# A change to a kernel

A Trainium2 kernel in raw Bass. Each change is traced through the code before it is run; then its result is given, and at the end why.

## The inputs

The reference program's inputs, by name, type and shape:

~~~text
x: float32 [4, 1024, 1024]
ctx_2048: float32 [4, 1024, 1024]
L0_attn_w_qkv: float32 [3072, 1024]
L0_attn_w_proj: float32 [1024, 1024]
L0_attn_b_proj: float32 [1024]
L0_xattn_w: float32 [1024]
L0_xattn_u: float32 [1024]
L0_ffn_w_r: float32 [1024]
L0_ffn_b_r: float32 []
L0_ffn_w1: float32 [1024, 4096]
L0_ffn_b1: float32 [4096]
L0_ffn_w2: float32 [4096, 1024]
L0_ffn_b2: float32 [1024]
~~~

## The kernel

This version passes the check below. Parts that the changes do not touch are left out, as marked.

~~~python
from contextlib import ExitStack
import concourse.bass as bass
from concourse import mybir
F32 = mybir.dt.float32
F32R = mybir.dt.float32r
I32 = mybir.dt.int32
ACT = mybir.ActivationFunctionType
ALU = mybir.AluOpType
ds = bass.ds
P = 128
B, T, C = 4, 1024, 1024
KT = C // P
TT = T // P
HALF = 512
HEAD = 32
DF = 4 * C
# ... lines 17 to 30 left out
    def sem(self, name):
        return self.ctx.enter_context(self.nc.semaphore(f"{self.tag}_{name}"))
def hold(engine, sem, value, spare):
    engine.wait_ge(sem, value)
    engine.sem_inc(spare, 1)
def product3(pe, out, w_hi, w_lo, x_hi, x_lo, start, stop):
    pe.matmul(out, w_hi, x_hi, start=start, stop=False)
    pe.matmul(out, w_hi, x_lo, start=False, stop=False)
    return pe.matmul(out, w_lo, x_hi, start=False, stop=stop)
def attention_phase(nc, x, w_kvq, w_p, b_p, consts_mask, ident_in, x1_dram, kT_dram):
    with ExitStack() as ctx:
        m = Tools(nc, ctx, "att")
        x_tok = m.sb("x_tok", [P, 2, C])
        xn = m.sb("xn", [P, 2, C])
        act_hi = m.sb("act_hi", [P, KT, T], F32R)
        act_lo = m.sb("act_lo", [P, KT, T], F32R)
        w_raw = m.sb("w_raw", [P, 2, 2048])
        w_hi = m.sb("w_hi", [P, 2, 2048], F32R)
        w_lo = m.sb("w_lo", [P, 2, 2048], F32R)
        kvb_hi = m.sb("kvb_hi", [P, KT, 256], F32R)
        kvb_lo = m.sb("kvb_lo", [P, KT, 256], F32R)
        kvb = m.sb("kvb", [P, 256])
        kT = m.sb("kT", [P, 2, KT, P])
        bias = m.sb("bias", [P, C])
        mask = m.sb("mask", [P, P])
        ident = m.sb("ident", [P, P])
# ... lines 57 to 61 left out
        with ExitStack() as kv_only:
            k = Tools(nc, kv_only, "attk")
            kv_hi = k.sb("kv_hi", [P, TT, 258], F32R)
            kv_lo = k.sb("kv_lo", [P, TT, 258], F32R)
        q_hi = m.sb("q_hi", [P, 2, HALF], F32R)
        q_lo = m.sb("q_lo", [P, 2, HALF], F32R)
        rden = m.sb("rden", [P, HALF])
        o = m.sb("o", [P, KT, T])
        pair = [m.ps(f"pair{i}", [P, 2, HALF]) for i in range(4)]
        const_in = m.sem("const_in")
        x_loaded = [m.sem(f"x_loaded{s}") for s in range(2)]
        stat_step, var_ready, rstd_ready = m.sem("stat_step"), m.sem("var_ready"), m.sem("rstd_ready")
        half_set = m.sem("half_set")
        xn_ready, tr_done = m.sem("xn_ready"), m.sem("tr_done")
        xt_hi, xt_lo = m.sem("xt_hi"), m.sem("xt_lo")
        raw_loaded = [m.sem(f"raw_loaded{s}") for s in range(2)]
        w_hi_ready, w_lo_ready = m.sem("w_hi_ready"), m.sem("w_lo_ready")
        kv_main, kv_hi_ready, kv_lo_ready = m.sem("kv_main"), m.sem("kv_hi_ready"), m.sem("kv_lo_ready")
        kv_free, vk_done = m.sem("kv_free"), m.sem("vk_done")
        ones_set = m.sem("ones_set")
        kvb_hi_ready, kvb_lo_ready = m.sem("kvb_hi_ready"), m.sem("kvb_lo_ready")
# ... lines 83 to 88 stand in the diff
        kt_evac = m.sem("kt_evac")
        kt_stored = [m.sem(f"kt_stored{s}") for s in range(2)]
        held = {e: m.sem(f"held_{e}") for e in ("sp", "act", "pool", "pe", "dve")}
        block = ctx.enter_context(nc.Block())
        def w_view(w, s):
            return w[:, s, :].rearrange("p (k n) -> p k n", k=KT)
        def o_view(w, s):
            return w[:, s, 0:KT * P].rearrange("p (k n) -> p k n", k=KT)
        @block.sync
        def _(sp):
            sp.dma_start(mask[:], consts_mask).then_inc(const_in, 16)
            sp.dma_start(ident[:], ident_in).then_inc(const_in, 16)
            sp.dma_start(bias[:], b_p.rearrange("(a n) -> a n", a=1).to_broadcast([P, C])).then_inc(const_in, 16)
            def load_weights(b, idx, s, src, row):
                sp.wait_ge(w_lo_ready, b * 16 + idx + 1)
                sp.dma_start(w_raw[:, s, :], src[ds(row * P, P), :]).then_inc(raw_loaded[s], 16)
# ... lines 105 to 116 stand in the diff
                    load_weights(b, s, s, w_kvq, s)
                with sp.Fori(1, TT // 2) as i:
                    for s in range(2):
                        load_x(b, i * 2 + s, i * 2 + s, s)
                for s in range(2):
                    load_x(b, 8 + s, s, s)
                with sp.Fori(1, 6) as i:
                    for s in range(2):
                        load_weights(b, i * 2 + s, s, w_kvq, i * 2 + s)
                with sp.Fori(0, 2) as i:
# ... lines 127 to 136 stand in the diff
            dve.wait_ge(xn_ready, n + 2)
            hold(dve, stat_step, n * 3 + 2, held["dve"])
            dve.bn_aggr(mv[:], stats[:]).then_inc(stat_step, 1)
            dve.wait_ge(stat_step, n * 3 + 3)
            dve.tensor_scalar(var_eps[:], mv[:, 1:2], LN_EPS, None, ALU.add).then_inc(var_ready, 1)
            dve.wait_ge(rstd_ready, n + 1)
            return dve.tensor_scalar(dst, src, mv[:, 0:1], rstd[:, 0:1], ALU.subtract, ALU.mult)
        @block.vector
        def _(dve):
            dve.sem_inc(xn_ready, 2)
            dve.sem_inc(xt_lo, 2)
            dve.sem_inc(kv_lo_ready, 4)
            dve.sem_inc(kvb_made, 4)
            dve.sem_inc(q_lo_ready, 4)
            dve.sem_inc(o_done, 2)
            dve.sem_inc(x1_ready, 2)
# ... lines 153 to 189 stand in the diff
                    dve.tensor_scalar(rden[:], pair[2 + u % 2][:, 1, :], ATT_EPS, None, ALU.add).then_inc(rden_step, 1)
                    dve.wait_ge(rden_step, (b * 16 + u) * 2 + 1)
                    dve.reciprocal(rden[:], rden[:]).then_inc(rden_step, 1)
                    dve.wait_ge(rden_step, (b * 16 + u) * 2 + 2)
                    dve.tensor_tensor(o[:, u // 2, u % 2 * HALF:u % 2 * HALF + HALF], pair[2 + u % 2][:, 0, :], rden[:],
                                      ALU.mult).then_inc(o_done, 1)
                for u in range(16):
                    dve.wait_ge(q_hi_ready, b * 16 + u + 1)
                    dve.scalar_tensor_tensor(q_lo[:, u % 2, :], pair[u % 4 // 2][:, u % 2, :], 0.0,
                                             q_hi[:, u % 2, :].bitcast(F32), ALU.max, ALU.subtract).then_inc(q_lo_ready, 1)
# ... lines 200 to 220 stand in the diff
            pool.memset(minus_half[:], -0.5).then_inc(half_set, 1)
            pool.wait_ge(half_set, 1)
            pool.wait_ge(const_in, 48)
            def low_weights(b, i, s):
                pool.wait_ge(w_hi_ready, b * 16 + i * 2 + s + 1)
                pool.tensor_tensor(w_lo[:, s, :], w_raw[:, s, :], w_hi[:, s, :].bitcast(F32),
                                   ALU.subtract).then_inc(w_lo_ready, 1)
            def inverse_deviation(n):
                pool.wait_ge(var_ready, n + 1)
                pool.tensor_tensor(rstd[:], var_eps[:], minus_half[:], ALU.pow).then_inc(rstd_ready, 1)
            with pool.Fori(0, B) as b:
                for s in range(2):
                    low_weights(b, 0, s)
                with pool.Fori(0, TT) as t:
                    inverse_deviation(b * 16 + t)
# ... lines 236 to 257 stand in the diff
                act.wait_ge(raw_loaded[s], b * 128 + i * 16 + 16)
                act.activation(w_hi[:, s, :], w_raw[:, s, :], ACT.Copy).then_inc(w_hi_ready, 1)
            with act.Fori(0, B) as b:
# ... lines 261 to 288 stand in the diff
                    act.activation(q_hi[:, u % 2, :], pair[u % 4 // 2][:, u % 2, :], ACT.Relu).then_inc(q_hi_ready, 1)
                    if u in (4, 8):
                        high_weights(b, 5, u // 4 - 1)
                with act.Fori(0, 2) as i:
                    for s in range(2):
# ... lines 294 to 314 stand in the diff
        def _(pe):
            pe.sem_inc(tr_done, 2)
            pe.sem_inc(kv_free, TT - 1)
            pe.sem_inc(nd_done, 2)
            pe.sem_inc(proj_done, 2)
# ... lines 320 to 356 stand in the diff
                    pe.wait_ge(o_done, b * 16 + u + 1)
                    for h in range(2):
                        mm = product3(pe, pair[2 + u % 2][:, h, :], kvb_hi[:, c, h * P:(h + 1) * P], kvb_lo[:, c, h * P:(h + 1) * P],
                                      q_hi[:, u % 2, :], q_lo[:, u % 2, :], True, True)
                    mm.then_inc(nd_done, 1)
                for u in range(16):
                    c, h = u // 2, u % 2
                    s = c // 2 % 2
                    if u % 4 == 0:
                        pe.wait_ge(w_lo_ready, b * 16 + 8 + c // 2 + 1 + 2)
                    pe.wait_ge(q_lo_ready, b * 16 + u + 1)
                    for k in range(KT):
                        mm = product3(pe, pair[u % 4 // 2][:, u % 2, :],
                                      w_view(w_hi, s)[:, k, c % 2 * P:c % 2 * P + P], w_view(w_lo, s)[:, k, c % 2 * P:c % 2 * P + P],
                                      act_hi[:, k, h * HALF:(h + 1) * HALF], act_lo[:, k, h * HALF:(h + 1) * HALF],
                                      k == 0, k == KT - 1)
                    mm.then_inc(q_main, 1)
                    if u == 0:
                        pe.wait_ge(kvb_lo_ready, b * 8 + 8 + 1)
# ... lines 376 to 401 stand in the diff
        k = m.sb("k", [P, 2, T])
        v = m.sb("v", [P, 2, T])
        top = m.sb("top", [P, T + 1])
        p = m.sb("p", [P, T + 1])
        q = m.sb("q", [P, T + 1])
        decay = m.sb("decay", [P, 2, T])
        new = m.sb("new", [P, 2, T])
        own = m.sb("own", [P, 2, T])
# ... lines 410 to 414 left out
        y_tok = m.sb("y_tok", [P, 2, TT, P])
        w_col = m.sb("w_col", [P, KT])
        u_col = m.sb("u_col", [P, KT])
        ident = m.sb("ident", [P, P])
        y_ps = [m.ps(f"y_ps{s}", [P, 2, HALF]) for s in range(2)]
# ... lines 420 to 428 left out
        held = {e: m.sem(f"held_{e}") for e in ("sp", "act", "pool", "pe", "dve")}
# ... lines 430 to 432 left out
        def _(sp):
            sp.dma_start(ident[:], ident_in).then_inc(const_in, 16)
            sp.dma_start(w_col[:], w_in).then_inc(const_in, 16)
            sp.dma_start(u_col[:], u_in).then_inc(const_in, 16)
            with sp.Fori(0, N // 2) as i:
                for s in range(2):
                    sp.wait_ge(y_ready, i * 2 + s + 1)
                    sp.dma_start(k[:, s, :], kT_dram[ds((i * 2 + s) * P, P), :]).then_inc(k_loaded[s], 16)
                    sp.dma_start(v[:, s, :], ctxT[ds((i * 2 + s) * P, P), :]).then_inc(k_loaded[s], 16)
        @block.gpsimd
        def _(pool):
            pool.sem_inc(logs_ready, 1)
            with pool.Fori(0, N // 2) as i:
                for s in range(2):
# ... lines 447 to 449 left out
                    pool.tensor_tensor(decay[:, s, :], top[:, 0:T], top[:, 1:T + 1], ALU.subtract).then_inc(logs_ready, 1)
                    pool.wait_ge(exps_ready, n * 3 + 3 + 1)
                    pool.wait_ge(y_ready, n + 1)
                    pool.tensor_tensor(own_v[:, s, :], own[:, s, :], v[:, s, :], ALU.mult).then_inc(own_v_ready, 1)
        @block.scalar
        def _(act):
            act.sem_inc(exps_ready, 1)
            act.sem_inc(y_evac, 1)
            for s in range(2):
                act.sem_inc(y_stored[s], 16)
            act.wait_ge(const_in, 48)
            with act.Fori(0, B) as b:
                for c in range(KT):
# ... lines 463 to 467 left out
                    act.activation(decay[:, s, :], decay[:, s, :], ACT.Exp, bias=w_col[:, c:c + 1]).then_inc(exps_ready, 1)
# ... lines 469 to 471 left out
                    act.activation(y_tok[:, s, :, :], y_ps[s][:].rearrange("p a (t c) -> p (a t) c", c=P),
                                   ACT.Copy).then_inc(y_evac, 1)
                    act.wait_ge(y_evac, n + 1 + 1)
                    act.dma_start(y_dram[ds(b * T, T), c * P:(c + 1) * P].rearrange("(t p) c -> p t c", p=P),
# ... lines 476 to 479 left out
        def _(dve):
            dve.sem_inc(y_ready, 2)
            dve.sem_inc(own_log, 1)
# ... lines 483 to 487 left out
            with dve.Fori(0, B) as b:
                for c in range(KT):
# ... lines 490 to 494 left out
                    dve.tensor_tensor_scan(top[:, 1:T + 1], w_col[:, c:c + 1].to_broadcast([P, T]), k[:, s, :],
                                           NO_PAST, ALU.add, ALU.max).then_inc(top_ready, 1)
                    dve.wait_ge(top_ready, n + 1)
                    dve.tensor_tensor(new[:, s, :], k[:, s, :], top[:, 1:T + 1], ALU.subtract).then_inc(own_log, 1)
                    dve.tensor_tensor(own[:, s, :], k[:, s, :], top[:, 0:T], ALU.subtract).then_inc(own_log, 1)
                    dve.wait_ge(own_log, n * 4 + 2 + 1)
                    dve.tensor_scalar(own[:, s, :], own[:, s, :], u_col[:, c:c + 1], R_CLAMP, ALU.add, ALU.min).then_inc(own_log, 2)
                    dve.wait_ge(exps_ready, n * 3 + 1 + 1)
                    dve.tensor_tensor(new_v[:], new[:, s, :], v[:, s, :], ALU.mult).then_inc(new_v_ready, 1)
                    dve.wait_ge(exps_ready, n * 3 + 2 + 1)
                    dve.wait_ge(new_v_ready, n + 1)
                    dve.tensor_tensor_scan(q[:, 1:T + 1], decay[:, s, :], new[:, s, :], 0.0, ALU.mult, ALU.add).then_inc(state_ready, 1)
                    dve.tensor_tensor_scan(p[:, 1:T + 1], decay[:, s, :], new_v[:], 0.0, ALU.mult, ALU.add).then_inc(state_ready, 1)
# ... lines 508 to 510 left out
                    dve.tensor_tensor(den[:], own[:, s, :], q[:, 0:T], ALU.add).then_inc(sum_ready, 1)
                    dve.wait_ge(own_v_ready, n + 1)
                    dve.tensor_tensor(num[:], own_v[:, s, :], p[:, 0:T], ALU.add).then_inc(sum_ready, 1)
# ... lines 514 to 520 left out
                    dve.tensor_tensor(y[:, s, :], num[:], den[:], ALU.mult).then_inc(y_ready, 1)
        @block.tensor
        def _(pe):
            pe.sem_inc(y_turned, 1)
            pe.wait_ge(const_in, 48)
            with pe.Fori(0, B) as b:
                for c in range(KT):
# ... lines 528 to 534 left out
                    for t in range(TT):
                        mm = pe.transpose(y_ps[s][:, t // 4, t % 4 * P:t % 4 * P + P], y[:, s, t * P:(t + 1) * P], ident[:])
                    mm.then_inc(y_turned, 1)
def select_phase(nc, x1_dram, y_dram, wr_in, br_in, tri_in, tok_in, score_dram, sel_dram, out):
    with ExitStack() as ctx:
        m = Tools(nc, ctx, "sel")
        x2 = m.sb("x2", [P, TT, C + 1])
        y = m.sb("y", [P, 2, C])
        xn = m.sb("xn", [P, C])
        w_r = m.sb("w_r", [P, C])
        b_r = m.sb("b_r", [P, 1])
        earlier = m.sb("earlier", [P, TT, T])
        tok = m.sb("tok", [P, TT])
        base = m.sb("base", [P, 1])
        tok_f = m.sb("tok_f", [P, TT])
        score = m.sb("score", [P, TT])
        row = m.sb("row", [P, T])
        scrap = m.sb("scrap", [P, T])
        above = m.sb("above", [P, TT])
        tied = m.sb("tied", [P, TT])
        rank = m.sb("rank", [P, TT])
        rank_i = m.sb("rank_i", [P, TT], I32)
# ... lines 557 to 562 left out
        x_loaded = [m.sem(f"x_loaded{s}") for s in range(2)]
# ... lines 564 to 568 left out
        held = {e: m.sem(f"held_{e}") for e in ("sp", "act", "pool", "pe", "dve")}
        block = ctx.enter_context(nc.Block())
        @block.sync
        def _(sp):
            sp.dma_start(w_r[:], wr_in.rearrange("(a n) -> a n", a=1).to_broadcast([P, C])).then_inc(const_in, 16)
# ... lines 574 to 576 left out
            with sp.Fori(0, B) as b:
                sp.wait_ge(rows_left, b + 1)
                hold(sp, x2_stored, b * 128 + 16, held["sp"])
                with sp.Fori(0, TT // 2) as i:
                    for s in range(2):
                        t = i * 2 + s
                        rows = ds(b * T + t * P, P)
                        sp.wait_ge(x2_ready, b * 8 + t + 1)
                        sp.dma_start(x2[:, ds(t, 1), 0:C].rearrange("p a n -> p (a n)"), x1_dram[rows, :]).then_inc(x_loaded[s], 16)
                        sp.dma_start(y[:, s, :], y_dram[rows, :]).then_inc(x_loaded[s], 16)
                sp.wait_ge(score_ready, b + 1)
                sp.dma_start(score_dram[ds(b * T, T)].rearrange("(p t) -> p t", p=P), score[:]).then_inc(score_stored, 16)
                sp.wait_ge(score_stored, b * 16 + 16)
                sp.dma_start(row[:], score_dram[ds(b * T, T)].rearrange("(a n) -> a n", a=1).to_broadcast([P, T])).then_inc(row_loaded, 16)
        @block.scalar
        def _(act):
            act.sem_inc(x2_stored, 16)
            with act.Fori(0, B) as b:
                with act.Fori(0, TT) as t:
                    act.wait_ge(x2_ready, b * 8 + t + 1 + 2)
                    act.dma_start(out[ds(b * T + t * P, P), :], x2[:, ds(t, 1), 0:C].rearrange("p a n -> p (a n)")).then_inc(x2_stored, 16)
            act.wait_ge(x2_stored, B * 128 + 16)
        @block.vector
        def _(dve):
            dve.sem_inc(x2_ready, 2)
            dve.sem_inc(counted, 1)
            dve.wait_ge(const_in, 64)
            dve.memset(base[:], 0.0).then_inc(base_step, 1)
            with dve.Fori(0, B) as b:
                dve.wait_ge(base_step, b * 2 + 1)
                dve.tensor_scalar(tok_f[:], tok[:], base[:, 0:1], None, ALU.add).then_inc(base_step, 1)
                dve.wait_ge(base_step, b * 2 + 2)
                for t in range(TT):
                    s = t % 2
                    first = (b * 8 + t) * 4
                    here = x2[:, t, 0:C]
                    dve.wait_ge(x_loaded[s], b * 128 + t // 2 * 32 + 32)
                    dve.tensor_copy(x2[:, t, C:C + 1].bitcast(I32), tok_f[:, t:t + 1])
                    dve.tensor_tensor(here, here, y[:, s, :], ALU.add).then_inc(x2_ready, 1)
                    dve.wait_ge(x2_ready, b * 8 + t + 1 + 2)
                    for h in range(2):
                        dve.bn_stats(stats[:, h, :], x2[:, t, h * HALF:(h + 1) * HALF]).then_inc(step, 1)
                    hold(dve, step, first + 2, held["dve"])
                    dve.bn_aggr(mv[:], stats[:]).then_inc(step, 1)
                    dve.wait_ge(step, first + 3)
                    dve.tensor_scalar(var_eps[:], mv[:, 1:2], LN_EPS, None, ALU.add).then_inc(var_ready, 1)
                    dve.wait_ge(rstd_ready, b * 8 + t + 1)
                    dve.wait_ge(counted, b * 24 + t + 1)
                    dve.tensor_scalar(xn[:], here, mv[:, 0:1], rstd[:, 0:1], ALU.subtract, ALU.mult).then_inc(step, 1)
                    dve.wait_ge(step, first + 4)
                    dve.tensor_tensor_reduce(scrap[:], xn[:], w_r[:], 1.0, 0.0, ALU.mult, ALU.add,
                                             rank[:, t:t + 1]).then_inc(counted, 1)
                dve.wait_ge(counted, b * 24 + 8 + 1)
                dve.tensor_scalar(score[:], rank[:], b_r[:, 0:1], None, ALU.add).then_inc(score_ready, 1)
                dve.wait_ge(score_ready, b + 1)
                dve.wait_ge(row_loaded, b * 16 + 16)
                for t in range(TT):
                    dve.wait_ge(counted, b * 24 + 8 + t * 2 + 1)
                    dve.tensor_scalar(scrap[:], row[:], score[:, t:t + 1], None, ALU.is_gt, ALU.add,
                                      accum_out=above[:, t:t + 1]).then_inc(counted, 1)
                    dve.wait_ge(counted, b * 24 + 9 + t * 2 + 1)
                    dve.scalar_tensor_tensor(scrap[:], row[:], score[:, t:t + 1], earlier[:, t, :],
                                             ALU.is_equal, ALU.mult, accum_out=tied[:, t:t + 1]).then_inc(counted, 1)
                dve.wait_ge(counted, b * 24 + 24 + 1)
                dve.tensor_tensor(above[:], above[:], tied[:], ALU.add).then_inc(rank_ready, 1)
                dve.wait_ge(rank_ready, b * 2 + 1)
                dve.wait_ge(rows_left, b + 1)
                dve.tensor_scalar(rank_i[:], above[:], base[:, 0:1], None, ALU.add).then_inc(rank_ready, 1)
                dve.wait_ge(rank_ready, b * 2 + 2)
                dve.tensor_scalar(base[:], base[:], float(T), None, ALU.add).then_inc(base_step, 1)
        @block.gpsimd
        def _(pool):
            pool.sem_inc(rows_left, 1)
            pool.memset(minus_half[:], -0.5).then_inc(half_set, 1)
            pool.wait_ge(half_set, 1)
            with pool.Fori(0, B) as b:
                with pool.Fori(0, TT) as t:
                    pool.wait_ge(var_ready, b * 8 + t + 1)
                    pool.tensor_tensor(rstd[:], var_eps[:], minus_half[:], ALU.pow).then_inc(rstd_ready, 1)
                hold(pool, rank_ready, b * 2 + 2, held["pool"])
                for t in range(TT):
                    pool.indirect_dma_start(sel_dram, bass.IndirectOffsetOnAxis(rank_i[:, t:t + 1], 0),
                                            x2[:, t, :], None).then_inc(scattered, 16)
                hold(pool, scattered, b * 128 + 128, rows_left)
def ffn_phase(nc, sel_dram, w1, b1_in, w2, b2_in, ident_in, out):
    ST = SEL // P
    FT = CHUNK // P
    with ExitStack() as ctx:
        m = Tools(nc, ctx, "ffn")
        x2 = m.sb("x2", [P, ST, C + 1])
        xn = m.sb("xn", [P, 2, C])
        xT_hi = m.sb("xT_hi", [P, KT, SEL], F32R)
        xT_lo = m.sb("xT_lo", [P, KT, SEL], F32R)
        w_raw = m.sb("w_raw", [P, 2, 4096])
        w1_hi = m.sb("w1_hi", [P, KT, CHUNK], F32R)
        w1_lo = m.sb("w1_lo", [P, KT, CHUNK], F32R)
        w2_hi = m.sb("w2_hi", [P, FT, C], F32R)
        w2_lo = m.sb("w2_lo", [P, FT, C], F32R)
# ... lines 675 to 677 left out
        acc = m.sb("acc", [P, ST, C])
        b1 = m.sb("b1", [P, DF // P])
        b2 = m.sb("b2", [P, C])
        ident = m.sb("ident", [P, P])
# ... lines 682 to 686 left out
        h_ps = [m.ps(f"h_ps{s}", [P, 2, HALF]) for s in range(2)]
        o_ps = [m.ps(f"o_ps{s}", [P, 2, HALF]) for s in range(2)]
        const_in, x_loaded, step = m.sem("const_in"), m.sem("x_loaded"), m.sem("step")
        xn_ready, tr_done, xt_hi, xt_lo = m.sem("xn_ready"), m.sem("tr_done"), m.sem("xt_hi"), m.sem("xt_lo")
# ... lines 691 to 696 left out
        held = {e: m.sem(f"held_{e}") for e in ("sp", "act", "pool", "pe", "dve")}
        block = ctx.enter_context(nc.Block())
        @block.sync
        def _(sp):
            sp.dma_start(ident[:], ident_in).then_inc(const_in, 16)
            sp.dma_start(b1[:], b1_in).then_inc(const_in, 16)
            sp.dma_start(b2[:], b2_in.rearrange("(a n) -> a n", a=1).to_broadcast([P, C])).then_inc(const_in, 16)
            with sp.Fori(0, B) as b:
                sp.wait_ge(rows_left, b + 1)
                sp.dma_start(x2[:], sel_dram[ds(b * T, SEL), :].rearrange("(t p) c -> p t c", p=P)).then_inc(x_loaded, 16)
                with sp.Fori(0, STEPS) as j:
                    sp.wait_ge(w1_lo_ready, b * STEPS + j + 1)
                    sp.dma_start(w_raw[:, 0, :], w1[ds(j * P, P), :]).then_inc(w1_loaded, 16)
# ... lines 710 to 737 left out
        def _(act):
            act.wait_ge(const_in, 48)
            with act.Fori(0, B) as b:
# ... lines 741 to 744 left out
                with act.Fori(0, STEPS) as j:
# ... lines 746 to 752 left out
                    for f in range(FT):
# ... lines 754 to 758 left out
                        act.activation(h[:, f % 2, :], h_ps[f // 2][:, f % 2, :], ACT.Gelu_apprx_tanh,
                                       bias=b1[:, ds(j * FT + f, 1)]).then_inc(h_ready, 1)
# ... lines 761 to 802 left out
        def _(pe):
# ... lines 804 to 806 left out
            with pe.Fori(0, B) as b:
                for t in range(ST):
# ... lines 809 to 811 left out
                    for k in range(KT):
                        mm = pe.transpose(h_ps[t % 2][:, k // 4, k % 4 * P:k % 4 * P + P], xn[:, t % 2, k * P:(k + 1) * P], ident[:])
                    mm.then_inc(tr_done, 1)
                hold(pe, xt_lo, b * 4 + 4, held["pe"])
                with pe.Fori(0, STEPS) as j:
                    n = b * STEPS + j
                    pe.wait_ge(w1_lo_ready, n + 1 + 1)
                    for f in range(FT):
                        for k in range(KT):
                            mm = product3(pe, h_ps[f // 2][:, f % 2, :], w1_hi[:, k, f * P:(f + 1) * P], w1_lo[:, k, f * P:(f + 1) * P],
# ... lines 822 to 824 left out
                    for t in range(ST):
# ... lines 826 to 829 left out
                        for c in range(2):
                            for f in range(FT):
                                if t == 0 and c == 0:
                                    pe.wait_ge(h_lo_ready, n * FT + f + 1 + 1)
                                mm = product3(pe, o_ps[t % 2][:, c, :], h_hi[:, f, t * P:(t + 1) * P], h_lo[:, f, t * P:(t + 1) * P],
# ... lines 835 to 837 left out
def build(nc, x, ctxT, w_kvq, w_p, b_p, w_decay, u_bonus, w_r, b_r, w1, b1, w2, b2, head_mask, identity, earlier, token, out):
    x1_dram = nc.dram_tensor("x1", [B * T, C], F32).ap()
    kT_dram = nc.dram_tensor("kT", [B * C, T], F32).ap()
# ... lines 841 to 889 left out
~~~

## The check

Each version is built for the chip and then run in the instruction-level simulator with its race detector on. The run must end, and the outputs must be finite and agree with the reference within bounds. A version can fail by a data race, a semaphore race, a deadlock, NaN or inf, wrong values, a read of memory that it has not written, or a refusal by the build. The simulator fills memory that was never written with NaN and refuses most reads of bytes that still belong to an earlier tile. The race detector takes semaphore waits and drains, with what follows from them, as order. Queue order serves between TensorE's matmuls and transposes, except in the row-tile case below; on another engine it does not order a compute instruction's write after an earlier compute instruction's read, whatever the distance. It also counts as data races, when nothing orders them, two engines on one PSUM bank and 32-partition quadrant, reads included; two matmuls from different row tiles of one tiling mode into one bank and quadrant; and two Pool instructions in which different Q7 cores both read or both write the same 16 partitions, the cores being counted from each operand's start partition. A wait on an engine's compute instruction covers its earlier compute instructions. Most reads of SBUF or PSUM bytes last written under another tensor's name are refused, padding included.

## Change 1, to the kernel above

~~~diff
--- before.py
+++ after.py
@@ -83,6 +83,7 @@
         kvb_made = m.sem("kvb_made")
         q_main, q_hi_ready, q_lo_ready = m.sem("q_main"), m.sem("q_hi_ready"), m.sem("q_lo_ready")
         nd_done, o_done, rden_step = m.sem("nd_done"), m.sem("o_done"), m.sem("rden_step")
+        wp_lo_dve = m.sem("wp_lo_dve")
         os_hi_ready, os_lo_ready = m.sem("os_hi_ready"), m.sem("os_lo_ready")
         xb_ready, proj_done, x1_ready = m.sem("xb_ready"), m.sem("proj_done"), m.sem("x1_ready")
         x1_stored = [m.sem(f"x1_stored{s}") for s in range(2)]
@@ -105,12 +106,9 @@
             def load_x(b, n, t, s):
                 sp.wait_ge(xn_ready, b * 16 + n + 1)
                 sp.dma_start(x_tok[:, s, :], x[ds(b * T + t * P, P), :]).then_inc(x_loaded[s], 16)
-            def store_x1(b, i):
-                for s in range(2):
-                    sp.wait_ge(x1_ready, b * 8 + i * 2 + s + 1 + 2)
-                    sp.dma_start(x1_dram[ds(b * T + (i * 2 + s) * P, P), :], x_tok[:, s, :]).then_inc(x1_stored[s], 16)
-                for s in range(2):
-                    hold(sp, x1_stored[s], b * 64 + i * 16 + 16, held["sp"])
+            def store_x1(b, t, s):
+                sp.wait_ge(x1_ready, b * 8 + t + 1 + 2)
+                sp.dma_start(x1_dram[ds(b * T + t * P, P), :], x_tok[:, s, :]).then_inc(x1_stored[s], 16)
             with sp.Fori(0, B) as b:
                 for s in range(2):
                     load_x(b, s, s, s)
@@ -127,10 +125,14 @@
                     for s in range(2):
                         load_weights(b, i * 2 + s + 12, s, w_p, i * 2 + s)
                 with sp.Fori(0, TT // 2 - 1) as i:
-                    store_x1(b, i)
                     for s in range(2):
+                        store_x1(b, i * 2 + s, s)
+                        hold(sp, x1_stored[s], b * 64 + i * 16 + 16, held["sp"])
                         load_x(b, i * 2 + s + 10, i * 2 + s + 2, s)
-                store_x1(b, TT // 2 - 1)
+                for s in range(2):
+                    store_x1(b, TT - 2 + s, s)
+                for s in range(2):
+                    hold(sp, x1_stored[s], b * 64 + 64, held["sp"])
         def layer_norm(dve, src, dst, n):
             for h in range(2):
                 dve.bn_stats(stats[:, h, :], src[:, h * HALF:(h + 1) * HALF]).then_inc(stat_step, 1)
@@ -153,37 +155,52 @@
             dve.sem_inc(kvb_lo_ready, 1)
             dve.wait_ge(const_in, 48)
             with dve.Fori(0, B) as b:
-                with dve.Fori(0, TT // 2) as i:
-                    for s in range(2):
-                        t = i * 2 + s
-                        dve.wait_ge(x_loaded[s], b * 128 + i * 16 + 16)
-                        dve.wait_ge(tr_done, b * 16 + t + 1)
-                        layer_norm(dve, x_tok[:, s, :], xn[:, s, :], b * 16 + t).then_inc(xn_ready, 1)
-                        dve.wait_ge(xt_hi, b * 8 + t + 1)
-                        dve.tensor_tensor(act_lo[:, :, ds(t * P, P)], pair[s][:].rearrange("p a (k t) -> p (a k) t", t=P),
-                                          act_hi[:, :, ds(t * P, P)].bitcast(F32), ALU.subtract).then_inc(xt_lo, 1)
+                def norm(t):
+                    s = t % 2
+                    dve.wait_ge(x_loaded[s], b * 128 + t // 2 * 16 + 16)
+                    dve.wait_ge(tr_done, b * 16 + t + 1)
+                    layer_norm(dve, x_tok[:, s, :], xn[:, s, :], b * 16 + t).then_inc(xn_ready, 1)
+                def low_xt(t):
+                    dve.wait_ge(xt_hi, b * 8 + t + 1)
+                    dve.tensor_tensor(act_lo[:, :, t * P:(t + 1) * P], pair[3][:].rearrange("p a (k t) -> p (a k) t", t=P),
+                                      act_hi[:, :, t * P:(t + 1) * P].bitcast(F32), ALU.subtract).then_inc(xt_lo, 1)
+                def low_kv(g, t):
+                    bank = pair[t % 4 // 2][:, t % 2, :]
+                    dve.wait_ge(kv_hi_ready, (b * 8 + g) * 8 + t + 1)
+                    dve.scalar_tensor_tensor(kv_lo[:, t, 0:P], bank[:, 0:P], 0.0, kv_hi[:, t, 0:P].bitcast(F32),
+                                             ALU.max, ALU.subtract)
+                    dve.tensor_tensor(kv_lo[:, t, P:2 * P], bank[:, P:2 * P], kv_hi[:, t, P:2 * P].bitcast(F32),
+                                      ALU.subtract).then_inc(kv_lo_ready, 1)
+                def head_blocks(g, s):
+                    vk = pair[2][:, s, :]
+                    dve.wait_ge(kvb_lo_ready, b * 8 + g + 1)
+                    dve.wait_ge(vk_done, b * 8 + g + 1 + 1)
+                    dve.tensor_tensor(kvb[:, 0:P], vk[:, 0:P], mask[:], ALU.mult).then_inc(kvb_made, 1)
+                    dve.tensor_scalar(kvb[:, P:2 * P], mask[:], vk[:, P:P + 1], None, ALU.mult).then_inc(kvb_made, 1)
+                    dve.wait_ge(kvb_hi_ready, b * 8 + g + 1)
+                    dve.tensor_tensor(kvb_lo[:, ds(g, 1), :].rearrange("p a n -> p (a n)"),
+                                      kvb[:], kvb_hi[:, ds(g, 1), :].rearrange("p a n -> p (a n)").bitcast(F32),
+                                      ALU.subtract).then_inc(kvb_lo_ready, 1)
+                def group(g, s):
+                    for t in range(TT):
+                        low_kv(g, t)
+                    head_blocks(g, s)
+                norm(0)
                 dve.wait_ge(o_done, b * 16 + 2)
                 dve.memset(kv_hi[:, :, 256:258].bitcast(F32), 1.0).then_inc(ones_set, 1)
                 dve.memset(kv_lo[:, :, 256:258].bitcast(F32), 0.0).then_inc(ones_set, 1)
-                with dve.Fori(0, KT // 2) as i:
-                    for s in range(2):
-                        g = i * 2 + s
-                        for t in range(TT):
-                            bank = pair[t % 4 // 2][:, t % 2, :]
-                            dve.wait_ge(kv_hi_ready, (b * 8 + g) * 8 + t + 1)
-                            dve.scalar_tensor_tensor(kv_lo[:, t, 0:P], bank[:, 0:P], 0.0, kv_hi[:, t, 0:P].bitcast(F32),
-                                                     ALU.max, ALU.subtract)
-                            dve.tensor_tensor(kv_lo[:, t, P:2 * P], bank[:, P:2 * P], kv_hi[:, t, P:2 * P].bitcast(F32),
-                                              ALU.subtract).then_inc(kv_lo_ready, 1)
-                        vk = pair[2][:, s, :]
-                        dve.wait_ge(kvb_lo_ready, b * 8 + g + 1)
-                        dve.wait_ge(vk_done, b * 8 + g + 1 + 1)
-                        dve.tensor_tensor(kvb[:, 0:P], vk[:, 0:P], mask[:], ALU.mult).then_inc(kvb_made, 1)
-                        dve.tensor_scalar(kvb[:, P:2 * P], mask[:], vk[:, P:P + 1], None, ALU.mult).then_inc(kvb_made, 1)
-                        dve.wait_ge(kvb_hi_ready, b * 8 + g + 1)
-                        dve.tensor_tensor(kvb_lo[:, ds(g, 1), :].rearrange("p a n -> p (a n)"),
-                                          kvb[:], kvb_hi[:, ds(g, 1), :].rearrange("p a n -> p (a n)").bitcast(F32),
-                                          ALU.subtract).then_inc(kvb_lo_ready, 1)
+                for t in range(TT):
+                    if t < TT - 1:
+                        norm(t + 1)
+                    low_xt(t)
+                    if t:
+                        low_kv(0, t - 1)
+                low_kv(0, TT - 1)
+                head_blocks(0, 0)
+                with dve.Fori(0, KT // 2 - 1) as i:
+                    group(i * 2 + 1, 1)
+                    group(i * 2 + 2, 0)
+                group(KT - 1, 1)
                 def attend(u):
                     dve.wait_ge(o_done, b * 16 + u + 2)
                     dve.wait_ge(nd_done, b * 16 + u + 1 + 2)
@@ -200,21 +217,28 @@
                     if u:
                         attend(u - 1)
                 attend(15)
-                with dve.Fori(0, TT // 2) as i:
-                    for s in range(2):
-                        t = i * 2 + s
-                        dve.wait_ge(os_hi_ready, b * 8 + t + 1)
-                        dve.tensor_tensor(o_view(w_lo, s), o[:, :, ds(t * P, P)], o_view(w_hi, s).bitcast(F32),
-                                          ALU.subtract).then_inc(os_lo_ready, 1)
-                    for s in range(2):
-                        t = i * 2 + s
-                        dve.wait_ge(proj_done, b * 8 + t + 1 + 2)
-                        dve.wait_ge(xb_ready, b * 8 + t + 1)
-                        dve.tensor_tensor(x_tok[:, s, :], pair[s][:].rearrange("p a n -> p (a n)"), x_tok[:, s, :],
-                                          ALU.add).then_inc(x1_ready, 1)
-                        dve.wait_ge(x1_ready, b * 8 + t + 1 + 2)
-                        dve.wait_ge(tr_done, b * 16 + 8 + t + 1)
-                        layer_norm(dve, x_tok[:, s, :], xn[:, s, :], b * 16 + 8 + t).then_inc(xn_ready, 1)
+                for j in (1, 3):
+                    dve.wait_ge(w_hi_ready, b * 16 + 12 + j + 1)
+                    cols = slice(j * 256, j * 256 + 256)
+                    dve.tensor_tensor(act_lo[:, :, cols], w_view(w_raw, j % 2), act_hi[:, :, cols].bitcast(F32),
+                                      ALU.subtract).then_inc(wp_lo_dve, 1)
+                def low_o(t):
+                    s = t % 2
+                    dve.wait_ge(os_hi_ready, b * 8 + t + 1)
+                    dve.tensor_tensor(o_view(w_lo, s), o[:, :, t * P:(t + 1) * P], o_view(w_hi, s).bitcast(F32),
+                                      ALU.subtract).then_inc(os_lo_ready, 1)
+                low_o(0)
+                for t in range(TT):
+                    s = t % 2
+                    if t < TT - 1:
+                        low_o(t + 1)
+                    dve.wait_ge(proj_done, b * 8 + t + 1 + 2)
+                    dve.wait_ge(xb_ready, b * 8 + t + 1)
+                    dve.tensor_tensor(x_tok[:, s, :], pair[s][:].rearrange("p a n -> p (a n)"), x_tok[:, s, :],
+                                      ALU.add).then_inc(x1_ready, 1)
+                    dve.wait_ge(x1_ready, b * 8 + t + 1 + 2)
+                    dve.wait_ge(tr_done, b * 16 + 8 + t + 1)
+                    layer_norm(dve, x_tok[:, s, :], xn[:, s, :], b * 16 + 8 + t).then_inc(xn_ready, 1)
         @block.gpsimd
         def _(pool):
             pool.sem_inc(w_lo_ready, 2)
@@ -236,22 +260,23 @@
                 with pool.Fori(1, 6) as i:
                     for s in range(2):
                         low_weights(b, i, s)
-                with pool.Fori(0, 2) as i:
-                    for s in range(2):
-                        pool.wait_ge(w_hi_ready, b * 16 + 12 + i * 2 + s + 1)
-                        cols = ds((i * 2 + s) * 256, 256)
-                        pool.tensor_tensor(act_lo[:, :, cols], w_view(w_raw, s), act_hi[:, :, cols].bitcast(F32),
+                for j in range(4):
+                    pool.wait_ge(w_hi_ready, b * 16 + 12 + j + 1)
+                    cols = slice(j * 256, j * 256 + 256)
+                    if j % 2 == 0:
+                        pool.tensor_tensor(act_lo[:, :, cols], w_view(w_raw, j % 2), act_hi[:, :, cols].bitcast(F32),
                                            ALU.subtract).then_inc(w_lo_ready, 1)
-                with pool.Fori(0, TT // 2) as i:
-                    for s in range(2):
-                        t = i * 2 + s
-                        pool.wait_ge(x_loaded[s], b * 128 + 64 + i * 16 + 16)
-                        pool.tensor_tensor(x_tok[:, s, :], x_tok[:, s, :], bias[:], ALU.add).then_inc(xb_ready, 1)
-                    for s in range(2):
-                        inverse_deviation(b * 16 + 8 + i * 2 + s)
+                    else:
+                        pool.wait_ge(wp_lo_dve, b * 2 + j // 2 + 1)
+                        pool.sem_inc(w_lo_ready, 1)
+                for t in range(TT):
+                    s = t % 2
+                    pool.wait_ge(x_loaded[s], b * 128 + 64 + t // 2 * 16 + 16)
+                    pool.tensor_tensor(x_tok[:, s, :], x_tok[:, s, :], bias[:], ALU.add).then_inc(xb_ready, 1)
+                    inverse_deviation(b * 16 + 8 + t)
         @block.scalar
         def _(act):
-            act.sem_inc(kt_evac, 1)
+            act.sem_inc(kt_evac, 2)
             for s in range(2):
                 act.sem_inc(kt_stored[s], 16)
             def high_weights(b, i, s):
@@ -261,28 +286,39 @@
                 act.wait_ge(proj_done, b * 8 + 2)
                 for s in range(2):
                     high_weights(b, 0, s)
-                with act.Fori(0, TT // 2) as i:
-                    for s in range(2):
-                        t = i * 2 + s
-                        act.wait_ge(tr_done, b * 16 + t + 1 + 2)
-                        act.activation(act_hi[:, :, ds(t * P, P)], pair[s][:].rearrange("p a (k t) -> p (a k) t", t=P),
-                                       ACT.Copy).then_inc(xt_hi, 1)
-                with act.Fori(0, KT // 2) as i:
-                    for s in range(2):
-                        g = i * 2 + s
-                        for t in range(TT):
-                            bank = pair[t % 4 // 2][:, t % 2, :]
-                            act.wait_ge(kv_main, (b * 8 + g) * 8 + t + 1)
-                            if t < TT - 1:
-                                act.wait_ge(kv_free, (b * 8 + g) * 7 + t + 1)
-                            else:
-                                act.wait_ge(vk_done, b * 8 + g + 1)
-                            act.activation(kv_hi[:, t, 0:P], bank[:, 0:P], ACT.Relu)
-                            act.activation(kv_hi[:, t, P:2 * P], bank[:, P:2 * P], ACT.Copy).then_inc(kv_hi_ready, 1)
-                        act.wait_ge(kvb_made, (b * 8 + g) * 2 + 2 + 4)
-                        act.activation(kvb_hi[:, ds(g, 1), :].rearrange("p a n -> p (a n)"), kvb[:],
-                                       ACT.Copy).then_inc(kvb_hi_ready, 1)
-                        high_weights(b, i + 1, s)
+                def high_xt(t):
+                    act.wait_ge(tr_done, b * 16 + t + 1 + 2)
+                    act.activation(act_hi[:, :, t * P:(t + 1) * P], pair[3][:].rearrange("p a (k t) -> p (a k) t", t=P),
+                                   ACT.Copy).then_inc(xt_hi, 1)
+                def high_kv(g, t):
+                    bank = pair[t % 4 // 2][:, t % 2, :]
+                    act.wait_ge(kv_main, (b * 8 + g) * 8 + t + 1)
+                    if t < TT - 1:
+                        act.wait_ge(kv_free, (b * 8 + g) * 7 + t + 1)
+                    else:
+                        act.wait_ge(vk_done, b * 8 + g + 1)
+                    act.activation(kv_hi[:, t, 0:P], bank[:, 0:P], ACT.Relu)
+                    act.activation(kv_hi[:, t, P:2 * P], bank[:, P:2 * P], ACT.Copy).then_inc(kv_hi_ready, 1)
+                def head_blocks_high(g):
+                    act.wait_ge(kvb_made, (b * 8 + g) * 2 + 2 + 4)
+                    act.activation(kvb_hi[:, ds(g, 1), :].rearrange("p a n -> p (a n)"), kvb[:],
+                                   ACT.Copy).then_inc(kvb_hi_ready, 1)
+                def group(g, s, i):
+                    for t in range(TT):
+                        high_kv(g, t)
+                    head_blocks_high(g)
+                    high_weights(b, i, s)
+                for t in range(TT):
+                    high_xt(t)
+                    if t:
+                        high_kv(0, t - 1)
+                high_kv(0, TT - 1)
+                head_blocks_high(0)
+                high_weights(b, 1, 0)
+                with act.Fori(0, KT // 2 - 1) as i:
+                    group(i * 2 + 1, 1, i + 1)
+                    group(i * 2 + 2, 0, i + 2)
+                group(KT - 1, 1, KT // 2)
                 for u in range(16):
                     act.wait_ge(q_main, b * 16 + u + 1)
                     act.wait_ge(nd_done, b * 16 + u + 1)
@@ -294,21 +330,28 @@
                         act.wait_ge(raw_loaded[s], b * 128 + 96 + i * 16 + 16)
                         act.activation(act_hi[:, :, ds((i * 2 + s) * 256, 256)], w_view(w_raw, s),
                                        ACT.Copy).then_inc(w_hi_ready, 1)
-                act.wait_ge(o_done, b * 16 + 16 + 2)
-                with act.Fori(0, TT // 2) as i:
-                    for s in range(2):
-                        t = i * 2 + s
-                        act.wait_ge(proj_done, b * 8 + t + 1)
-                        act.activation(o_view(w_hi, s), o[:, :, ds(t * P, P)], ACT.Copy).then_inc(os_hi_ready, 1)
-                    for s in range(2):
-                        t = i * 2 + s
-                        act.wait_ge(tr_done, b * 16 + 8 + t + 1 + 2)
-                        act.wait_ge(kt_stored[s], b * 64 + i * 16 + 16)
-                        act.activation(kT[:, s, :, :], pair[2 + s][:].rearrange("p a (k t) -> p (a k) t", t=P),
-                                       ACT.Copy).then_inc(kt_evac, 1)
-                        act.wait_ge(kt_evac, b * 8 + t + 1 + 1)
-                        act.dma_start(kT_dram[ds(b * C, C), ds(t * P, P)].rearrange("(k c) t -> c k t", c=P),
-                                      kT[:, s, :, :]).then_inc(kt_stored[s], 16)
+                def high_o(t):
+                    s = t % 2
+                    act.wait_ge(o_done, b * 16 + (15 if t < TT // 2 else 16) + 2)
+                    act.wait_ge(proj_done, b * 8 + t + 1)
+                    act.activation(o_view(w_hi, s), o[:, :, t * P:(t + 1) * P], ACT.Copy).then_inc(os_hi_ready, 1)
+                def turned_k(t):
+                    s = t % 2
+                    act.wait_ge(tr_done, b * 16 + 8 + t + 1 + 2)
+                    act.wait_ge(kt_stored[s], b * 64 + t // 2 * 16 + 16)
+                    act.activation(kT[:, s, :, :], pair[2 + s][:].rearrange("p a (k t) -> p (a k) t", t=P),
+                                   ACT.Copy).then_inc(kt_evac, 1)
+                    act.wait_ge(kt_evac, b * 8 + t + 1 + 2)
+                    act.dma_start(kT_dram[ds(b * C, C), t * P:(t + 1) * P].rearrange("(k c) t -> c k t", c=P),
+                                  kT[:, s, :, :]).then_inc(kt_stored[s], 16)
+                high_o(0)
+                high_o(1)
+                for t in range(TT):
+                    if t:
+                        turned_k(t - 1)
+                    if t + 2 < TT:
+                        high_o(t + 2)
+                turned_k(TT - 1)
             for s in range(2):
                 act.wait_ge(kt_stored[s], B * 64 + 16)
         @block.tensor
@@ -320,37 +363,50 @@
             pe.sem_inc(vk_done, 1)
             pe.wait_ge(const_in, 48)
             with pe.Fori(0, B) as b:
-                with pe.Fori(0, TT // 2) as i:
-                    for s in range(2):
-                        t = i * 2 + s
-                        pe.wait_ge(xn_ready, b * 16 + t + 1 + 2)
-                        pe.wait_ge(xt_lo, b * 8 + t + 1)
-                        for k in range(KT):
-                            mm = pe.transpose(pair[s][:, k // 4, k % 4 * P:k % 4 * P + P],
-                                              xn[:, s, k * P:(k + 1) * P], ident[:])
-                        mm.then_inc(tr_done, 1)
-                pe.wait_ge(xt_lo, b * 8 + 8 + 2)
-                hold(pe, ones_set, b * 2 + 2, held["pe"])
-                with pe.Fori(0, KT // 2) as i:
-                    for s in range(2):
-                        g = i * 2 + s
-                        n = (b * 8 + g) * 8
-                        pe.wait_ge(w_lo_ready, b * 16 + g + 1 + 2)
-                        pe.wait_ge(kvb_made, (b * 8 + g) * 2 + 2)
-                        def k_times_v(t):
-                            pe.wait_ge(kv_lo_ready, n + t + 1 + 4)
-                            return product3(pe, pair[2][:, s, 0:130], kv_hi[:, t, 0:P], kv_lo[:, t, 0:P],
-                                            kv_hi[:, t, P:258], kv_lo[:, t, P:258], t == 0, t == TT - 1)
-                        for t in range(TT):
-                            pe.wait_ge(kv_lo_ready, n + t + 1)
-                            for k in range(KT):
-                                mm = product3(pe, pair[t % 4 // 2][:, t % 2, 0:256],
-                                              act_hi[:, k, t * P:(t + 1) * P], act_lo[:, k, t * P:(t + 1) * P],
-                                              w_view(w_hi, s)[:, k, :], w_view(w_lo, s)[:, k, :], k == 0, k == KT - 1)
-                            mm.then_inc(kv_main, 1)
-                            if t:
-                                k_times_v(t - 1).then_inc(kv_free, 1)
-                        k_times_v(TT - 1).then_inc(vk_done, 1)
+                def turn_xn(t):
+                    pe.wait_ge(xn_ready, b * 16 + t + 1 + 2)
+                    pe.wait_ge(xt_lo, b * 8 + t + 2)
+                    for k in range(KT):
+                        mm = pe.transpose(pair[3][:, k // 4, k % 4 * P:k % 4 * P + P],
+                                          xn[:, t % 2, k * P:(k + 1) * P], ident[:])
+                    mm.then_inc(tr_done, 1)
+                def k_and_v(g, s, t):
+                    pe.wait_ge(kv_lo_ready, (b * 8 + g) * 8 + t + 1)
+                    for k in range(KT):
+                        mm = product3(pe, pair[t % 4 // 2][:, t % 2, 0:256],
+                                      act_hi[:, k, t * P:(t + 1) * P], act_lo[:, k, t * P:(t + 1) * P],
+                                      w_view(w_hi, s)[:, k, :], w_view(w_lo, s)[:, k, :], k == 0, k == KT - 1)
+                    mm.then_inc(kv_main, 1)
+                def k_times_v(g, s, t):
+                    pe.wait_ge(kv_lo_ready, (b * 8 + g) * 8 + t + 1 + 4)
+                    mm = product3(pe, pair[2][:, s, 0:130], kv_hi[:, t, 0:P], kv_lo[:, t, 0:P],
+                                  kv_hi[:, t, P:258], kv_lo[:, t, P:258], t == 0, t == TT - 1)
+                    mm.then_inc(vk_done if t == TT - 1 else kv_free, 1)
+                def group_start(g):
+                    pe.wait_ge(w_lo_ready, b * 16 + g + 1 + 2)
+                    pe.wait_ge(kvb_made, (b * 8 + g) * 2 + 2)
+                def group(g, s):
+                    group_start(g)
+                    for t in range(TT):
+                        k_and_v(g, s, t)
+                        if t:
+                            k_times_v(g, s, t - 1)
+                    k_times_v(g, s, TT - 1)
+                turn_xn(0)
+                group_start(0)
+                pe.wait_ge(ones_set, b * 2 + 2)
+                for t in range(TT):
+                    if t < TT - 1:
+                        turn_xn(t + 1)
+                    pe.wait_ge(xt_lo, b * 8 + t + 1 + 2)
+                    k_and_v(0, 0, t)
+                    if t:
+                        k_times_v(0, 0, t - 1)
+                k_times_v(0, 0, TT - 1)
+                with pe.Fori(0, KT // 2 - 1) as i:
+                    group(i * 2 + 1, 1)
+                    group(i * 2 + 2, 0)
+                group(KT - 1, 1)
                 def numerator_denominator(u):
                     c = u // 2
                     pe.wait_ge(q_lo_ready, b * 16 + u + 1 + 4)
@@ -376,26 +432,31 @@
                     if u:
                         numerator_denominator(u - 1)
                 numerator_denominator(15)
-                hold(pe, w_lo_ready, b * 16 + 16 + 2, held["pe"])
-                with pe.Fori(0, TT // 2) as i:
-                    for s in range(2):
-                        t = i * 2 + s
-                        pe.wait_ge(os_lo_ready, b * 8 + t + 1)
-                        pe.wait_ge(x1_ready, b * 8 + t + 1)
-                        for h in range(2):
-                            for k in range(KT):
-                                mm = product3(pe, pair[s][:, h, :], o_view(w_hi, s)[:, k, :], o_view(w_lo, s)[:, k, :],
-                                              act_hi[:, k, h * HALF:(h + 1) * HALF], act_lo[:, k, h * HALF:(h + 1) * HALF],
-                                              k == 0, k == KT - 1)
-                        mm.then_inc(proj_done, 1)
-                    for s in range(2):
-                        t = i * 2 + s
-                        pe.wait_ge(xn_ready, b * 16 + 8 + t + 1 + 2)
-                        pe.wait_ge(kt_evac, b * 8 + i * 2 + 1)
+                def project(t):
+                    s = t % 2
+                    pe.wait_ge(os_lo_ready, b * 8 + t + 1)
+                    pe.wait_ge(x1_ready, b * 8 + t + 1)
+                    for h in range(2):
+                        if t == 0:
+                            pe.wait_ge(w_lo_ready, b * 16 + 14 + h * 2 + 2)
                         for k in range(KT):
-                            mm = pe.transpose(pair[2 + s][:, k // 4, k % 4 * P:k % 4 * P + P],
-                                              xn[:, s, k * P:(k + 1) * P], ident[:])
-                        mm.then_inc(tr_done, 1)
+                            mm = product3(pe, pair[s][:, h, :], o_view(w_hi, s)[:, k, :], o_view(w_lo, s)[:, k, :],
+                                          act_hi[:, k, h * HALF:(h + 1) * HALF], act_lo[:, k, h * HALF:(h + 1) * HALF],
+                                          k == 0, k == KT - 1)
+                    mm.then_inc(proj_done, 1)
+                def turn_k(t):
+                    s = t % 2
+                    pe.wait_ge(xn_ready, b * 16 + 8 + t + 1 + 2)
+                    pe.wait_ge(kt_evac, b * 8 + t + 1)
+                    for k in range(KT):
+                        mm = pe.transpose(pair[2 + s][:, k // 4, k % 4 * P:k % 4 * P + P],
+                                          xn[:, s, k * P:(k + 1) * P], ident[:])
+                    mm.then_inc(tr_done, 1)
+                for t in range(TT):
+                    project(t)
+                    if t:
+                        turn_k(t - 1)
+                turn_k(TT - 1)
 def wkv_phase(nc, kT_dram, ctxT, w_in, u_in, ident_in, y_dram):
     with ExitStack() as ctx:
         m = Tools(nc, ctx, "wkv")
~~~

### Trace

1. The hunks in order.
 - New semaphore `wp_lo_dve`.
 - SP: `store_x1` per tile, each with its own `hold` (`x_tok`, `x1_stored`).
 - DVE phase 1: normalisation interleaved with group 0; transposes now in `pair[3]`; the `kv_hi`/`kv_lo` memsets move up.
 - DVE tail: low parts of w_p columns 1 and 3 into `act_lo`; output loop skewed by one tile.
 - Pool: w_p columns 0 and 2, and `sem_inc(w_lo_ready, 1)` for 1 and 3; `xb` and `inverse_deviation` alternate.
 - ACT: `kt_evac` preset 2; interleaved group 0; `high_o` starts after 15 attends; `turned_k` skewed.
 - PE: the same skews; `project` waits on `w_lo_ready` per half; two holds dropped.

2. SP. `store_x1(b, t, s)` waits `x1_ready >= 8b+t+3`; the preset is 2, so t+1 real. For i=0, s=0 it stores tile 0, holds for `x1_stored[0] >= 64b+16`, then `load_x(b, 10, 2, 0)` waits `xn_ready >= 16b+11`, which is 9 real, the norm of output tile 0. At i=2 the hold is 64b+48, and after the last pair 64b+64: four stores per slot. The reload follows both the store and the norm's read. Sound.

3. `pair[3]` in phase 1. `turn_xn(t)` waits `xt_lo >= 8b+t+2`, preset 2, so `low_xt(t-1)` has finished, and that waited `xt_hi`. Both readers precede the overwrite for t=1 to 7. For t=0 that term only covers the previous batch's `low_xt(7)`.

4. Does `turn_xn(0)` of batch b+1 overwrite `pair[3]` while ACT's `turned_k(7)` still reads it? No `kt_evac` wait stands there. Follow `xn_ready`: `norm(0)` needs `rstd_ready`; Pool gives it only after `low_weights(b, 0, 0)`, which waits `w_hi_ready >= 16(b+1)+1`. ACT produces that after `turned_k(7)`, which itself contains `act.wait_ge(kt_evac, b * 8 + t + 1 + 2)`, preset 2, so all 8 evacuations. The chain kt_evac, w_hi_ready, rstd_ready, xn_ready orders it.

5. Group 0 progress.
 - DVE runs norm 0, memsets, norm 1, low_xt 0, norm 2, low_xt 1, low_kv 0.
 - PE runs turn 0, turn 1, k_and_v 0, turn 2, k_and_v 1, k_times_v 0.
 - ACT runs high_xt 0, high_xt 1, high_kv 0, high_xt 2, high_kv 1.
 - `turn_xn(1)` needs norm 1 and low_xt 0, both before any low_kv. `norm(2)` waits `tr_done >= 16b+3`, preset 2, so turn 0. `low_kv(0, 0)` needs k_and_v 0, after turn 1.
 - At t=6 DVE does norm 7, low_xt 6, low_kv 5; PE has issued turn 6 and k_and_v 5. At the end `low_kv(0, 7)` and `head_blocks(0, 0)` follow `k_times_v` with `vk_done`.
 - SP loads x8 and x9 before weight 2, but group 0 uses weight 0 only. No cycle.

6. Banks and counts in the groups. `k_and_v` waits `kv_lo_ready` at t+1 with preset 4, so low_kv(t-4) freed its bank. `kv_free` is preset 7 with 7 per group, so `high_kv(g,t)` follows `k_times_v(g-1,t)`. `kvb_made` 2g+2 with preset 4 means block g-2 is done, the previous user of that `pair[2]` bank. ACT's weights after g=0,1,2,...,6,7 are pairs (1,0),(1,1),(2,0),...,(4,0),(4,1): weights 2 to 9, as before.

7. The operands of `k_and_v(0,0,t)`: `pe.wait_ge(xt_lo, b * 8 + t + 1 + 2)` means low_xt(t), which waited high_xt(t). The column blocks of `act_hi` written later are disjoint.

8. Earlier memsets over bytes shared with `q_hi`, `q_lo`, `rden` and `o`. Can previous reads be open? DVE waits `o_done >= 16b+2`, all earlier attends. Previous `high_o(7)` gave os_hi, `low_o(7)` gave os_lo, project 7 gave proj_done, which DVE waited for. Closed. PE waits `ones_set` plainly before its first `k_times_v`.

9. w_p parts. DVE j=1 waits `w_hi_ready` 16b+14, so ACT has passed `q_main` 16 and PE no longer reads xT in `act_lo`. Columns 256 to 511 are disjoint from Pool's. `wp_lo_dve` reaches 2b+1 at j=1 and 2b+2 at j=3; Pool waits exactly these. Load 15 waits `w_lo_ready` 16b+16, 14 real, after j=1's read of slot 1. DVE j=1 needs only load 13, so j=3 is reachable: no deadlock.

10. Can Pool's `sem_inc` for j=1 pass its own j=0 subtract? DVE j=1 does not wait for Pool j=0, and the Trainium skill warns that an increment on a sequencer-only instruction may fire while an engine instruction is in flight. Load 14 waits 13 real, which then could be met by j=1's increment while Pool reads slot 0. The check states that a wait on an engine's compute instruction covers its earlier compute instructions, and both increments come from Pool in queue order; under that rule load 14 is ordered. The point rests on `sem_inc` counting as such an instruction, so it stays a risk. `project` itself needs 14 and then 16 real, all increments either way.

11. Output loop. `high_o(0..3)` waits 15 real attends: attend 14 has written the last block of columns 0 to 511, while attend 15 writes only 512 to 1023 of block 7. Tiles 4 to 7 wait 16. The overwrite of `w_hi` by `high_o(t+2)` waits project t. ACT had already waited `q_main` 16, so the q matmuls have left `w_hi`.

12. `project(t)` reuses `pair[t%2]` after `x1_ready` t-1 real, tile t-2 read. `turn_k(t)` waits `kt_evac` 8b+t+1, preset 2, so evacuation t-2 is done. `pair[3]` for `turn_k(1)` follows attend 15, since DVE's `low_o` and norms come after it. `norm` for tile t waits turn t-2.

13. Skew progress: PE project 0, project 1, turn 0, project 2. Project 1 needs low_o 1, which DVE issues before its wait on project 0. Project 2 needs `high_o(2)` (after project 0), `low_o(2)` (DVE trip 1, after norm 0) and x1 of tile 0. Pool does xb 0, deviation 0, xb 1, deviation 1; tile 1 was loaded early, and tile 2's load needs only tile 0's store and norm 0. DVE finishes norm 7, PE turn 7, ACT `turned_k(7)`. No cycle.

14. Legality: DVE's new subtract takes SBUF operands starting at partition 0; Pool touches no PSUM; each bank keeps its size.

15. Forecast. The riskiest reuse, `pair[3]` across batches, closes through ACT's `kt_evac` wait and Pool's `low_weights`. The one open point is Pool's bare `sem_inc` beside its own subtract, which would be a semaphore or data race if Pool order did not cover it; by the check's stated rule it does. A pass is expected.

Verdict before the run: it passes the check (chance of passing: 73 in 100).

### Result

The version failed with a semaphore race.

~~~text
SemaphoreRace: Pool (I-1305) increments semaphore 114:att_w_lo_ready from 15 to 16 and is not ordered after SP (I-6358)'s wait for it >= 15, which can be met by Pool (I-1296) (incremented it to 15) and also by this update: on hardware the wait may pass after either.
~~~

## Trying a fix

Step 10 found it: I-1296 is the j=0 subtract, I-1305 the j=1 `sem_inc`, and SP's wait for 15 guards load 14. Queue order does not cover it. Pool must wait for its preceding subtract first.

~~~diff
--- before.py
+++ after.py
@@ -269,4 +269,5 @@
                     else:
                         pool.wait_ge(wp_lo_dve, b * 2 + j // 2 + 1)
+                        pool.wait_ge(w_lo_ready, b * 16 + 12 + j + 2)
                         pool.sem_inc(w_lo_ready, 1)
                 for t in range(TT):
~~~

With the preset of 2, the new wait asks for 16b+15 at j=1 and 16b+17 at j=3, exactly what the preceding subtract supplies. Each bare increment then follows the increment that SP's wait counted. Pool waits only for its own earlier instruction, so no cycle arises, and no count changes. The remaining risk is another fault in the large reordering, hidden behind this first message. Chance of passing: 85 in 100.

The patched version passed the check.

The run confirms the cure: with the one added wait the check reports neither this race nor another it had hidden; the patched version was not run on a chip. Nothing orders DVE's subtract against Pool's of the same pair, and at j=3 Pool holds tile 0's bias add until its j=2 subtract completes. DVE could wait for Pool's subtract instead, which would put the two in order; that was not tried. The added wait at j=3 was not tested alone.

## Why change 1 failed

An increment that a wait did not count but that could also meet it must be ordered after that wait or after the increments it counted; the issue of a bare `sem_inc` behind an engine instruction gives neither. The passing kernel ran all four w_p subtracts on Pool, each carrying its own increment. The Trainium skill's PSUM page says the sequencer waits for dispatch, not completion. So on a chip SP's load can overwrite the slot during the subtract; that timing was not run.

The trace in hindsight. Step 10 went wrong in its closing. It found the right pair, then dismissed it with "a wait on an engine's compute instruction covers its earlier compute instructions". That rule was assumed to reach a standalone `sem_inc`, though the same step had cited the warning that such an increment may fire while an engine instruction is in flight. "Both increments come from Pool in queue order" is issue order, not completion order.

The printed code showed the gap: the j=1 branch has no wait on `w_lo_ready`, while the DVE subtract behind `wp_lo_dve` needs `w_hi_ready` 16b+14 and nothing from Pool's j=0 subtract. Step 15 inherits the error in forecasting a pass. Step 9's claim for load 15 stands, since a value of 16 needs both increments. Step 5 has one order reversed, without effect on the result: `k_times_v(0, 0, 7)` waits for `low_kv(0, 7)`, and only `head_blocks(0, 0)` follows its `vk_done`.

To carry over. When work moves to another engine and the old engine keeps the count with a bare `sem_inc`, check that the bare increment is ordered after each wait that does not count it, or after the increments which that wait counted. A wait on the engine's own previous counted instruction gives that order, and so can a chain through another engine; queue order behind an engine instruction does not.
